# A change to a kernel

A Trainium2 kernel in raw Bass. Each change is traced through the code before it is run; then its result is given, and at the end why.

## The inputs

From the reference program:

~~~python
kernel_name = 'mk_conv_seq_d2_conv_nhwc256_4ca787'
~~~

The reference program's inputs, by name, type and shape:

~~~text
x: float32 [4, 64, 256, 256]
L0_conv_z: float32 [1, 256, 33]
L0_conv_Xw1: float32 [33, 64]
L0_conv_Xb1: float32 [64]
L0_conv_Xw2: float32 [64, 64]
L0_conv_Xb2: float32 [64]
L0_conv_Xw3: float32 [64, 64]
L0_conv_Xb3: float32 [64]
L0_conv_Xwo: float32 [64, 64]
L0_conv_Xfreq: float32 [1, 64]
L0_conv_Yw1: float32 [33, 64]
L0_conv_Yb1: float32 [64]
L0_conv_Yw2: float32 [64, 64]
L0_conv_Yb2: float32 [64]
L0_conv_Yw3: float32 [64, 64]
L0_conv_Yb3: float32 [64]
L0_conv_Ywo: float32 [64, 64]
L0_conv_Yfreq: float32 [1, 64]
L0_conv_bias: float32 [64]
L1_conv_weights: float32 [64, 256, 256]
L1_conv_gamma: float32 [64]
L1_conv_beta: float32 [64]
~~~

## The kernel

This version passes the check below.

~~~python
import math
from contextlib import ExitStack
import concourse.bass as bass
import numpy as np
from concourse import mybir
F32 = mybir.dt.float32
F32R = mybir.dt.float32r
ALU = mybir.AluOpType
ACT = mybir.ActivationFunctionType
P = 128
BLOCKS = 2
SIDE = P * BLOCKS
EMB = 33
ORDER = 64
PAD = P + SIDE
BN_EPS = 1e-5
COL_ZT, COL_W1 = 0, SIDE
COL_BIAS, COL_FREQ = COL_W1 + P, COL_W1 + P + 3
COL_W2, COL_W3, COL_WO = (COL_FREQ + 1 + i * P for i in range(3))
COL_DECAY = COL_WO + P
COL_CHAN = COL_DECAY + SIDE
ROUND_MAGIC = 1.5 * 2.0 ** 23
TWO_PI_BELOW = float(np.nextafter(np.float32(2.0 * math.pi), np.float32(0.0)))
WARM_FIRST, WARM_LAYER, WARM_TOEPLITZ = 3, 4, 28
UNROLL = 8
LOAD_AHEAD = 4
LAG_T = 1
LAG_W, LAG_U, LAG_Z, LAG_RED = 2, 2, 3, 4
LAG_MEAN = 6
LAG_SPREAD, LAG_NORM = 7, 9
LAG_LOAD_XT, LAG_LOAD_T, LAG_LOAD_W, LAG_LOAD_X = 1, 3, 3, 5
LAG_STORE = LOAD_AHEAD + LAG_NORM + 1
END_STEPS = 1
class Step:
    def __init__(self, body, place):
        self.body, self.place = body, place
    def static(self):
        return isinstance(self.body, int)
    def number(self, offset=0):
        return self.body * UNROLL + (self.place + offset)
    def channel(self, offset=0):
        return self.body * (UNROLL // 2) + (self.place // 2 + offset)
    def trail(self, lag):
        return Step(self.body, self.place - lag)
    def first_of_channel(self):
        return self.place % 2 == 0
    def half(self):
        return self.place % 2
    def slot(self, n):
        return self.place % n
    def ring(self, n):
        return self.place // 2 % n
    def turn(self, n):
        return self.body * (UNROLL // (2 * n)) + (self.place // 2 // n + 1)
def run_steps(engine, pairs, fill, last_lag, stage):
    for s in range(fill):
        stage(Step(s // UNROLL, s % UNROLL))
    with engine.Fori(fill // UNROLL, pairs // UNROLL) as body:
        for place in range(UNROLL):
            stage(Step(body, place))
    for s in range(pairs, pairs + last_lag + 1):
        stage(Step(s // UNROLL, s % UNROLL))
def build(nc, x, xt, wt, params, out):
    CH, IMGS = xt.shape[0], xt.shape[2]
    PAIR = IMGS // 2
    PAIRS = CH * 2
    assert IMGS == 4 and PAIRS % UNROLL == 0
    GROUPS = IMGS * BLOCKS
    XR = 4
    NPARAM = params.shape[1]
    def active(st):
        return not st.static() or 0 <= st.number() < PAIRS
    def starts(st):
        return st.first_of_channel() and active(st)
    def ending(st, count):
        return st.static() and PAIRS - count <= st.number() < PAIRS
    def second_pair(st):
        return st.static() and st.number() == 1
    def wait(eng, sem, st, offset):
        if not st.static() or st.number(offset) > 0:
            eng.wait_ge(sem, st.number(offset))
    def wait_chan(eng, sem, st, offset):
        if not st.static() or st.channel(offset) > 0:
            eng.wait_ge(sem, st.channel(offset))
    with ExitStack() as ctx:
        def sb(name, shape, dt=F32):
            return ctx.enter_context(nc.sbuf_tensor(name, shape, dt))
        def ps(name, shape):
            return ctx.enter_context(nc.psum_tensor(name, shape, F32))
        def sem(name):
            return ctx.enter_context(nc.semaphore(name))
        pad_dram = nc.dram_tensor("filters_padded", [2, CH, PAD], F32, kind="Internal")
        par = sb("par", [P, NPARAM])
        freq_turns = sb("freq_turns", [P, 1])
        ones = sb("ones", [P, P], F32R)
        minus_half = sb("minus_half", [P, 1])
        xt_sb = sb("xt_sb", [P, XR, IMGS, BLOCKS, SIDE])
        x_sb = sb("x_sb", [P, 4, BLOCKS, PAIR, SIDE])
        xh = sb("xh", [P, 4, PAIR, BLOCKS, SIDE], F32R)
        xl = sb("xl", [P, 4, PAIR, BLOCKS, SIDE], F32R)
        toep_whole = sb("toep_whole", [P, XR, 2, SIDE])
        toep = sb("toep", [P, 2, 2, 2, SIDE], F32R)
        uh = sb("uh", [P, 2, BLOCKS, PAIR, SIDE], F32R)
        ul = sb("ul", [P, 2, BLOCKS, PAIR, SIDE], F32R)
        z_sb = sb("z_sb", [P, XR, 2, BLOCKS, PAIR, SIDE])
        out_sb = sb("out_sb", [P, 2, BLOCKS, PAIR, SIDE])
        zh = sb("zh", [P, 2, BLOCKS, PAIR, SIDE], F32R)
        zl = sb("zl", [P, 2, BLOCKS, PAIR, SIDE], F32R)
        w_sb = sb("w_sb", [P, 2, BLOCKS, SIDE])
        wh = sb("wh", [P, 2, BLOCKS, SIDE], F32R)
        wl = sb("wl", [P, 2, BLOCKS, SIDE], F32R)
        products = sb("products", [P, 2, BLOCKS, PAIR, SIDE], mybir.dt.bfloat16)
        red = sb("red", [P, XR, GROUPS])
        stat = sb("stat", [P, XR, GROUPS, 6])
        mv = sb("mv", [P, XR, 2])
        dev = sb("dev", [P, XR, 1])
        moment = sb("moment", [P, XR, 1])
        to_average = sb("to_average", [P, XR, 4], F32R)
        averages = sb("averages", [P, XR, 2])
        veps = sb("veps", [P, XR, 1])
        rstd = sb("rstd", [P, XR, 1])
        gain = sb("gain", [P, XR, 1])
        spacer = sb("spacer", [P, 1])
        centred = sb("centred", [P, XR, GROUPS])
        shift0 = sb("shift0", [P, XR, GROUPS])
        shift = sb("shift", [P, XR, GROUPS])
        early = [z_sb[:, i].rearrange("p c k b w -> p (c k b w)") for i in range(XR)]
        filt = early[2][:, 0:PAD]
        arg, turns, part, hid = (early[3][:, i * SIDE:(i + 1) * SIDE] for i in range(4))
        ps_u = ps("ps_u", [P, BLOCKS, PAIR, SIDE])
        ps_z = ps("ps_z", [P, BLOCKS, PAIR, SIDE])
        ps_c = ps("ps_c", [P, BLOCKS, PAIR, SIDE])
        ps_avg = ps("ps_avg", [P, 4])
        first_landed = sem("first_landed")
        weights_landed = sem("weights_landed")
        rest_landed = sem("rest_landed")
        const_ready = sem("const_ready")
        layer_done = sem("layer_done")
        reduced = sem("reduced")
        hid_ready = sem("hid_ready")
        filt_ready = sem("filt_ready")
        filt_stored = sem("filt_stored")
        xt_landed = [sem(f"xt_landed{i}") for i in range(XR)]
        x_landed = [sem(f"x_landed{i}") for i in range(4)]
        t_landed = [sem(f"t_landed{i}") for i in range(XR)]
        w_landed = [sem(f"w_landed{i}") for i in range(2)]
        th_ready = sem("th_ready")
        tl_ready = sem("tl_ready")
        xh_ready = sem("xh_ready")
        xl_ready = sem("xl_ready")
        wh_ready = sem("wh_ready")
        wl_ready = sem("wl_ready")
        u_done = sem("u_done")
        uh_ready = sem("uh_ready")
        ul_ready = sem("ul_ready")
        y_done = sem("y_done")
        z_ready = sem("z_ready")
        zh_ready = sem("zh_ready")
        zl_ready = sem("zl_ready")
        c_done = sem("c_done")
        bn_ready = sem("bn_ready")
        red_ready = sem("red_ready")
        shifted = sem("shifted")
        mv_ready = sem("mv_ready")
        mean_high = sem("mean_high")
        mean_in = sem("mean_in")
        averaged = sem("averaged")
        averages_ready = sem("averages_ready")
        dev_ready = sem("dev_ready")
        moment_ready = sem("moment_ready")
        moment_high = sem("moment_high")
        moment_in = sem("moment_in")
        veps_ready = sem("veps_ready")
        rstd_ready = sem("rstd_ready")
        gain_ready = sem("gain_ready")
        centred_ready = sem("centred_ready")
        shift0_ready = sem("shift0_ready")
        shift_ready = sem("shift_ready")
        norm_done = sem("norm_done")
        last_done = sem("last_done")
        stored = [sem(f"stored{h}") for h in range(2)]
        def chan_value(kind, st):
            return par[:, bass.ds(st.channel(COL_CHAN + kind * CH), 1)]
        def u_bank(us):
            return ps_c if second_pair(us) else ps_u
        block = ctx.enter_context(nc.Block())
        @block.sync
        def _(sp):
            for start, end, landed in ((0, COL_W2, first_landed), (COL_W2, COL_DECAY, weights_landed),
                                       (COL_DECAY, NPARAM, rest_landed)):
                sp.dma_start(par[:, start:end], params[:, start:end]).then_inc(landed, 16)
            def load_xt(m, slot):
                sp.dma_start(xt_sb[:, slot, :, :, :].rearrange("p b k h -> p (b k h)"),
                             xt[m, :, :, :, :].rearrange("p b k h -> p (b k h)"))\
                    .then_inc(xt_landed[slot], 16)
            def load_x(m, h, slot):
                sp.dma_start(x_sb[:, slot, :, :, :].rearrange("p k b w -> p (k b w)"),
                             x[m, :, h, :, :, :].rearrange("p k b w -> p (k b w)"))\
                    .then_inc(x_landed[slot], 16)
            def load_w(m, slot):
                sp.dma_start(w_sb[:, slot, :, :].rearrange("p k w -> p (k w)"),
                             wt[m, :, :, :].rearrange("p k w -> p (k w)"))\
                    .then_inc(w_landed[slot], 16)
            def load_toeplitz(m, slot):
                src = bass.AP(pad_dram, m * PAD + 1, [[1, P], [CH * PAD, 2], [1, SIDE]])
                sp.dma_start(toep_whole[:, slot, :, :], src).then_inc(t_landed[slot], 16)
            load_xt(0, 0)
            load_w(0, 0)
            load_xt(1, 1)
            sp.wait_ge(filt_ready, 1)
            sp.dma_start(pad_dram[:, :, :].rearrange("f c n -> (f c) n"), filt[:, :])\
                .then_inc(filt_stored, 16)
            sp.wait_ge(filt_stored, 16)
            def stage(st):
                done = st.trail(LAG_STORE)
                if active(done):
                    m, h = done.channel(), done.half()
                    normed = z_sb[:, done.ring(XR), h] if ending(done, 4) else out_sb[:, h]
                    if ending(done, 3):
                        sp.wait_ge(last_done, done.number() - (PAIRS - 3) + 1)
                    else:
                        wait(sp, norm_done, done, 1)
                    sp.dma_start(out[m, :, h, :, :, :].rearrange("p k b w -> p (k b w)"),
                                 normed.rearrange("p k b w -> p (k b w)"))\
                        .then_inc(stored[h], 16)
                ts = st.trail(LAG_LOAD_T)
                if starts(ts):
                    wait(sp, u_done, ts, -2 * XR + 2)
                    load_toeplitz(ts.channel(), ts.ring(XR))
                ws = st.trail(LAG_LOAD_W)
                if starts(ws) and not (ws.static() and ws.channel() < 1):
                    wait_chan(sp, wl_ready, ws, -1)
                    load_w(ws.channel(), ws.ring(2))
                xs = st.trail(LAG_LOAD_X)
                if active(xs):
                    wait(sp, z_ready, xs, -3)
                    load_x(xs.channel(), xs.half(), xs.slot(4))
                ts = st.trail(LAG_LOAD_XT)
                if starts(ts) and not (ts.static() and ts.channel() < 2):
                    wait(sp, u_done, ts, -2 * XR + 2)
                    load_xt(ts.channel(), ts.ring(XR))
            run_steps(sp, PAIRS, 2 * UNROLL, LAG_STORE, stage)
            for h in range(2):
                sp.wait_ge(stored[h], 16 * CH)
        @block.gpsimd
        def _(pool):
            nc.gpsimd.memset(filt[:, 0:P], 0.0).then_inc(const_ready, 1)
            nc.gpsimd.memset(ones[:, :].bitcast(F32), 1.0 / P).then_inc(const_ready, 1)
            nc.gpsimd.memset(minus_half[:, :], -0.5).then_inc(const_ready, 1)
            nc.gpsimd.memset(to_average[:, :, :].bitcast(F32), 0.0).then_inc(const_ready, 1)
            pool.wait_ge(const_ready, 4)
            def stage(st):
                co = st.trail(LAG_NORM)
                if starts(co):
                    r = co.ring(XR)
                    wait_chan(pool, veps_ready, co, 2)
                    nc.gpsimd.tensor_tensor(rstd[:, r], veps[:, r], minus_half[:, :], ALU.pow)\
                        .then_inc(rstd_ready, 1)
                    wait_chan(pool, rstd_ready, co, 1)
                    nc.gpsimd.tensor_tensor(gain[:, r], rstd[:, r], chan_value(1, co), ALU.mult)\
                        .then_inc(gain_ready, 1)
                    wait_chan(pool, averages_ready, co, 1 + ending(co, 4) + ending(co, 2))
                    nc.gpsimd.tensor_tensor(centred[:, r], red[:, r],
                                            averages[:, r, 0:1].broadcast_to([P, GROUPS]), ALU.subtract)\
                        .then_inc(centred_ready, 1)
                    wait_chan(pool, gain_ready, co, 1)
                    wait_chan(pool, centred_ready, co, 1)
                    nc.gpsimd.tensor_tensor(shift0[:, r], centred[:, r],
                                            gain[:, r].broadcast_to([P, GROUPS]), ALU.mult)\
                        .then_inc(shift0_ready, 1)
                    wait_chan(pool, shift0_ready, co, 1)
                    nc.gpsimd.tensor_tensor(shift[:, r], shift0[:, r],
                                            chan_value(2, co).broadcast_to([P, GROUPS]), ALU.add)\
                        .then_inc(shift_ready, 1)
                if active(st):
                    wait(pool, xh_ready, st, 1)
                    r, h = st.ring(XR), st.half()
                    nc.gpsimd.tensor_tensor(xl[:, st.slot(4)], xt_sb[:, r, PAIR * h:PAIR * (h + 1)],
                                            xh[:, st.slot(4)].bitcast(F32), ALU.subtract)\
                        .then_inc(xl_ready, 1)
                ws = st.trail(LAG_W)
                if starts(ws):
                    r = ws.ring(2)
                    wait_chan(pool, wh_ready, ws, 1)
                    nc.gpsimd.tensor_tensor(wl[:, r], w_sb[:, r], wh[:, r].bitcast(F32),
                                            ALU.subtract).then_inc(wl_ready, 1)
                zs = st.trail(LAG_Z)
                if active(zs) and not ending(zs, 2):
                    wait(pool, zh_ready, zs, 1)
                    r, h = zs.ring(XR), zs.half()
                    nc.gpsimd.tensor_tensor(zl[:, zs.slot(2)], z_sb[:, r, h],
                                            zh[:, zs.slot(2)].bitcast(F32), ALU.subtract)\
                        .then_inc(zl_ready, 1)
            run_steps(pool, PAIRS, 2 * UNROLL, LAG_NORM + 1, stage)
        @block.scalar
        def _(act):
            for layer in range(3):
                act.wait_ge(reduced, 3 * layer + 4)
                nc.scalar.activation(hid[:, :], part[:, :], ACT.Sin, scale=TWO_PI_BELOW)\
                    .then_inc(hid_ready, 1)
            def stage(st):
                if active(st):
                    r, h = st.ring(XR), st.half()
                    if h == 0:
                        act.wait_ge(xt_landed[r], st.turn(XR) * 16)
                    wait(act, u_done, st, -3)
                    nc.scalar.activation(xh[:, st.slot(4)], xt_sb[:, r, PAIR * h:PAIR * (h + 1)],
                                         ACT.Copy).then_inc(xh_ready, 1)
                ts = st.trail(LAG_T)
                if starts(ts):
                    r = ts.ring(XR)
                    act.wait_ge(t_landed[r], ts.turn(XR) * 16)
                    wait(act, y_done, ts, -2)
                    nc.scalar.activation(toep[:, ts.ring(2), :, 0], toep_whole[:, r], ACT.Copy)\
                        .then_inc(th_ready, 1)
                ws = st.trail(LAG_W)
                if starts(ws):
                    r = ws.ring(2)
                    act.wait_ge(w_landed[r], ws.turn(2) * 16)
                    wait(act, c_done, ws, -2)
                    nc.scalar.activation(wh[:, r], w_sb[:, r], ACT.Copy).then_inc(wh_ready, 1)
                us = st.trail(LAG_U)
                if active(us):
                    wait(act, u_done, us, 1)
                    wait(act, y_done, us, -1)
                    nc.scalar.activation(uh[:, us.slot(2)], u_bank(us)[:, :, :, :], ACT.Copy)\
                        .then_inc(uh_ready, 1)
                no = st.trail(LAG_NORM)
                if active(no) and not ending(no, 3):
                    if no.first_of_channel():
                        wait_chan(act, shift_ready, no, 1)
                    r, h = no.ring(XR), no.half()
                    to = out_sb[:, h]
                    if ending(no, 4):
                        to = z_sb[:, r, h]
                    elif not no.static() or no.channel() > 0:
                        act.wait_ge(stored[h], no.channel() * 16)
                    for k in range(BLOCKS):
                        for b in range(PAIR):
                            g = (h * BLOCKS + k) * PAIR + b
                            last = nc.scalar.activation(to[:, k, b], z_sb[:, r, h, k, b], ACT.Identity,
                                                        bias=shift[:, r, g:g + 1], scale=gain[:, r])
                    last.then_inc(norm_done, 1)
                zs = st.trail(LAG_Z)
                if active(zs):
                    wait(act, z_ready, zs, 1)
                    wait(act, c_done, zs, -1)
                    r, h = zs.ring(XR), zs.half()
                    nc.scalar.activation(zh[:, zs.slot(2)], z_sb[:, r, h],
                                         ACT.Copy).then_inc(zh_ready, 1)
            run_steps(act, PAIRS, 2 * UNROLL, LAG_NORM, stage)
        @block.tensor
        def _(pe):
            def mm(o, a, b, start, stop):
                return nc.tensor.matmul(o, a, b, start=start, stop=stop)
            def keep_warm(count):
                for _ in range(count):
                    mm(ps_c[:, 0], ones[:, :], ones[:, :].unsqueeze(1).broadcast_to([P, SIDE * PAIR // P, P]), True, True)
            pe.wait_ge(const_ready, 4)
            keep_warm(WARM_FIRST)
            pe.wait_ge(first_landed, 16)
            mm(ps_u[:, 0, 0, :], par[0:EMB, COL_W1:COL_W1 + P], par[0:EMB, COL_ZT:COL_ZT + SIDE],
               True, True).then_inc(layer_done, 1)
            pe.wait_ge(weights_landed, 16)
            for layer, col in enumerate((COL_W2, COL_W3, COL_WO)):
                keep_warm(WARM_LAYER)
                pe.wait_ge(hid_ready, layer + 1)
                mm(ps_u[:, 0, 0, :], par[:, col:col + P], hid[:, :], True, True).then_inc(layer_done, 1)
            pe.wait_ge(filt_ready, 1)
            keep_warm(WARM_TOEPLITZ)
            def product_y(zs):
                wait(pe, ul_ready, zs, 1)
                wait(pe, z_ready, zs, 0)
                s, t = zs.slot(2), zs.ring(2)
                for a in range(BLOCKS):
                    for h in range(a + 1):
                        cols = slice(P * (a - h), P * (a - h + 1))
                        t_h, t_l = toep[:, t, 0, 0, cols], toep[:, t, 0, 1, cols]
                        mm(ps_z[:, a], t_h, uh[:, s, h], h == 0, False)
                        mm(ps_z[:, a], t_h, ul[:, s, h], False, False)
                        last = mm(ps_z[:, a], t_l, uh[:, s, h], False, h == a)
                last.then_inc(y_done, 1)
            def product_c(cs, bank):
                wait_chan(pe, wl_ready, cs, 1)
                wait(pe, zl_ready, cs, 1)
                s, w = cs.slot(2), cs.ring(2)
                for a in range(BLOCKS):
                    for k in range(BLOCKS):
                        w_h, w_l = wh[:, w, k, P * a:P * (a + 1)], wl[:, w, k, P * a:P * (a + 1)]
                        mm(bank[:, a], w_h, zh[:, s, k], k == 0, False)
                        mm(bank[:, a], w_h, zl[:, s, k], False, False)
                        last = mm(bank[:, a], w_l, zh[:, s, k], False, k == BLOCKS - 1)
                last.then_inc(c_done, 1)
            def average(slot):
                mm(ps_avg[:, :], ones[:, :], to_average[:, slot], True, True).then_inc(averaged, 1)
            def stage(st):
                us = st.trail(LAG_U)
                if active(us):
                    r, t = us.ring(XR), us.ring(2)
                    if us.first_of_channel():
                        wait_chan(pe, tl_ready, us, 1)
                    wait(pe, xl_ready, us, 1)
                    if not second_pair(us):
                        wait(pe, ul_ready, us, 0)
                    s = us.slot(4)
                    for h in range(BLOCKS):
                        rows = slice(P * h, P * (h + 1))
                        for b in range(PAIR):
                            o = u_bank(us)[:, h, b, :]
                            mm(o, xh[:, s, b, 0, rows], toep[:, t, 1, 0, :], True, False)
                            mm(o, xh[:, s, b, 0, rows], toep[:, t, 1, 1, :], False, False)
                            mm(o, xl[:, s, b, 0, rows], toep[:, t, 1, 0, :], False, False)
                            last = mm(o[:, P:SIDE], xt_sb[:, r, PAIR * us.half() + b, 1, rows],
                                      toep_whole[:, r, 1, 0:P], False, True)
                    last.then_inc(u_done, 1)
                zs = st.trail(LAG_Z)
                if active(zs):
                    product_y(zs)
                cs = st.trail(LAG_RED)
                if active(cs):
                    wait(pe, red_ready, cs, 0)
                    product_c(cs, ps_c)
                ms = st.trail(LAG_MEAN)
                if starts(ms):
                    wait_chan(pe, mean_in, ms, 1)
                    wait_chan(pe, moment_in, ms, 0)
                    wait_chan(pe, averages_ready, ms, 0)
                    average(ms.ring(XR))
            run_steps(pe, PAIRS, UNROLL, END_STEPS, stage)
            end = [Step(0, i) for i in range(PAIRS - 2, PAIRS)]
            product_y(end[1])
            pe.wait_ge(moment_in, CH - 2)
            pe.wait_ge(averages_ready, CH - 2)
            average((CH - 2) % XR)
            pe.wait_ge(red_ready, PAIRS - 2)
            product_c(end[0], ps_c)
            product_c(end[1], ps_u)
            for i, channel in enumerate((CH - 2, CH - 1)):
                pe.wait_ge(mean_in, channel + 1)
                pe.wait_ge(averages_ready, CH - 1 + 2 * i)
                average(channel % XR)
                pe.wait_ge(moment_in, channel + 1)
                pe.wait_ge(averages_ready, CH + 2 * i)
                average((channel + 1) % XR)
        @block.vector
        def _(dve):
            dve.wait_ge(first_landed, 16)
            nc.vector.tensor_scalar(freq_turns[:, :], par[:, COL_FREQ:COL_FREQ + 1], 1.0 / (2.0 * math.pi),
                                    None, ALU.mult).then_inc(reduced, 1)
            for layer in range(3):
                dve.wait_ge(layer_done, layer + 1)
                dve.wait_ge(reduced, 3 * layer + 1)
                nc.vector.tensor_scalar(arg[:, :], ps_u[:, 0, 0, :],
                                        par[:, COL_BIAS + layer:COL_BIAS + layer + 1],
                                        freq_turns[:, 0:1], ALU.add, ALU.mult).then_inc(reduced, 1)
                dve.wait_ge(reduced, 3 * layer + 2)
                nc.vector.tensor_scalar(turns[:, :], arg[:, :], ROUND_MAGIC, ROUND_MAGIC,
                                        ALU.add, ALU.subtract).then_inc(reduced, 1)
                dve.wait_ge(reduced, 3 * layer + 3)
                if layer > 0:
                    dve.wait_ge(hid_ready, layer)
                nc.vector.tensor_tensor(part[:, :], arg[:, :], turns[:, :], ALU.subtract)\
                    .then_inc(reduced, 1)
            dve.wait_ge(layer_done, 4)
            dve.wait_ge(rest_landed, 16)
            dve.wait_ge(const_ready, 4)
            nc.vector.tensor_tensor(filt[:, P:PAD], ps_u[:, 0, 0, :], par[:, COL_DECAY:COL_DECAY + SIDE],
                                    ALU.mult).then_inc(filt_ready, 1)
            def read_averages(slot):
                nc.vector.tensor_reduce(averages[:, slot].unsqueeze(2),
                                        ps_avg[:, :].rearrange("p (q h) -> p q h", h=2),
                                        mybir.AxisListType.X, ALU.add).then_inc(averages_ready, 1)
            def add_epsilon(slot):
                nc.vector.tensor_scalar(veps[:, (slot - 1) % XR], averages[:, slot, 1:2], BN_EPS, None,
                                        ALU.add).then_inc(veps_ready, 1)
            def second_moment(vs):
                r, after = vs.ring(XR), (vs.ring(XR) + 1) % XR
                nc.vector.tensor_scalar(dev[:, r], mv[:, r, 0:1], averages[:, r, 0:1], None,
                                        ALU.subtract).then_inc(dev_ready, 1)
                wait_chan(dve, dev_ready, vs, 1)
                nc.vector.scalar_tensor_tensor(out=moment[:, r], in0=dev[:, r], scalar=dev[:, r],
                                               in1=mv[:, r, 1:2], op0=ALU.mult, op1=ALU.add)\
                    .then_inc(moment_ready, 1)
                wait_chan(dve, moment_ready, vs, 1)
                nc.vector.tensor_copy(to_average[:, after, 2:3], moment[:, r]).then_inc(moment_high, 1)
                wait_chan(dve, moment_high, vs, 1)
                nc.vector.tensor_tensor(to_average[:, after, 3:4], moment[:, r],
                                        to_average[:, after, 2:3].bitcast(F32), ALU.subtract)\
                    .then_inc(moment_in, 1)
            def mean_of_partition(ms):
                r = ms.ring(XR)
                wait(dve, red_ready, ms, 2)
                wait(dve, bn_ready, ms, 2)
                means = stat[:, r].rearrange("p g (h s) -> p g h s", h=2)[:, :, :, 1]
                nc.vector.tensor_tensor(
                    means, means,
                    red[:, r].unsqueeze(2).broadcast_to([P, GROUPS, 2]),
                    ALU.add).then_inc(shifted, 1)
                wait_chan(dve, shifted, ms, 1)
                nc.vector.memset(spacer[:, :], 0.0)
                nc.vector.bn_aggr(mv[:, r], stat[:, r].rearrange("p g s -> p (g s)"))\
                    .then_inc(mv_ready, 1)
                wait_chan(dve, mv_ready, ms, 1)
                nc.vector.tensor_copy(to_average[:, r, 0:1], mv[:, r, 0:1]).then_inc(mean_high, 1)
                wait_chan(dve, mean_high, ms, 1)
                nc.vector.tensor_tensor(to_average[:, r, 1:2], mv[:, r, 0:1],
                                        to_average[:, r, 0:1].bitcast(F32), ALU.subtract)\
                    .then_inc(mean_in, 1)
            def whole_z(zs):
                r, h = zs.ring(XR), zs.half()
                dve.wait_ge(x_landed[zs.slot(4)], zs.turn(2) * 16)
                wait(dve, norm_done, zs, 1 - 2 * XR)
                wait(dve, y_done, zs, 1)
                nc.vector.scalar_tensor_tensor(
                    out=z_sb[:, r, h].rearrange("p k b w -> p (k b w)"),
                    in0=x_sb[:, zs.slot(4)].rearrange("p k b w -> p (k b w)"),
                    scalar=chan_value(0, zs), in1=ps_z[:, :, :, :].rearrange("p k b w -> p (k b w)"),
                    op0=ALU.mult, op1=ALU.add).then_inc(z_ready, 1)
            def low_z(zs):
                wait(dve, zh_ready, zs, 1)
                wait(dve, zl_ready, zs, 0)
                nc.vector.tensor_tensor(zl[:, zs.slot(2)], z_sb[:, zs.ring(XR), zs.half()],
                                        zh[:, zs.slot(2)].bitcast(F32), ALU.subtract)\
                    .then_inc(zl_ready, 1)
            def reduce_rows(cs, bank):
                r, h = cs.ring(XR), cs.half()
                wait(dve, c_done, cs, 1)
                for k in range(BLOCKS):
                    for b in range(PAIR):
                        g = (h * BLOCKS + k) * PAIR + b
                        last = nc.vector.tensor_tensor_reduce(
                            products[:, cs.slot(2), k, b], z_sb[:, r, h, k, b], bank[:, k, b],
                            1.0 / math.sqrt(SIDE), 0.0, ALU.mult, ALU.add, red[:, r, g:g + 1])
                last.then_inc(red_ready, 1)
            def statistics(zs):
                wait(dve, z_ready, zs, 1)
                r, h = zs.ring(XR), zs.half()
                for k in range(BLOCKS):
                    for b in range(PAIR):
                        last = nc.vector.bn_stats(stat[:, r, (h * BLOCKS + k) * PAIR + b],
                                                  z_sb[:, r, h, k, b])
                last.then_inc(bn_ready, 1)
            def stage(st):
                vs = st.trail(LAG_SPREAD)
                if starts(vs):
                    wait_chan(dve, averaged, vs, 1)
                    read_averages(vs.ring(XR))
                    wait_chan(dve, averages_ready, vs, 1)
                    add_epsilon(vs.ring(XR))
                    second_moment(vs)
                ts = st.trail(LAG_T)
                if starts(ts):
                    t = ts.ring(2)
                    wait_chan(dve, th_ready, ts, 1)
                    nc.vector.tensor_tensor(toep[:, t, :, 1], toep_whole[:, ts.ring(XR)],
                                            toep[:, t, :, 0].bitcast(F32), ALU.subtract)\
                        .then_inc(tl_ready, 1)
                ms = st.trail(LAG_MEAN)
                if starts(ms):
                    mean_of_partition(ms)
                us = st.trail(LAG_U)
                if active(us):
                    wait(dve, uh_ready, us, 1)
                    nc.vector.tensor_tensor(ul[:, us.slot(2)], u_bank(us)[:, :, :, :],
                                            uh[:, us.slot(2)].bitcast(F32), ALU.subtract)\
                        .then_inc(ul_ready, 1)
                zs = st.trail(LAG_Z)
                if active(zs):
                    whole_z(zs)
                cs = st.trail(LAG_RED)
                if active(cs):
                    reduce_rows(cs, ps_c)
                if active(zs) and not ending(zs, 2):
                    statistics(zs)
            run_steps(dve, PAIRS, 2 * UNROLL, END_STEPS, stage)
            end = [Step(0, i) for i in range(PAIRS - 2, PAIRS)]
            before, final = Step(0, PAIRS - 4), Step(0, PAIRS - 2)
            def next_average(count, slot):
                dve.wait_ge(averaged, count)
                read_averages(slot)
                dve.wait_ge(averages_ready, count)
            low_z(end[0])
            whole_z(end[1])
            next_average(CH - 1, before.ring(XR))
            add_epsilon(before.ring(XR))
            statistics(end[0])
            low_z(end[1])
            reduce_rows(end[0], ps_c)
            mean_of_partition(before)
            statistics(end[1])
            next_average(CH, before.ring(XR))
            second_moment(before)
            reduce_rows(end[1], ps_u)
            next_average(CH + 1, final.ring(XR))
            add_epsilon(final.ring(XR))
            mean_of_partition(final)
            next_average(CH + 2, final.ring(XR))
            second_moment(final)
            next_average(CH + 3, CH % XR)
            add_epsilon(CH % XR)
            for i in range(PAIRS - 3, PAIRS):
                r, h = i // 2 % XR, i % 2
                dve.wait_ge(shift_ready, i // 2 + 1)
                for k in range(BLOCKS):
                    for b in range(PAIR):
                        g = (h * BLOCKS + k) * PAIR + b
                        rows = z_sb[:, r, h, k, b]
                        last = nc.vector.tensor_scalar(rows, rows, gain[:, r], shift[:, r, g:g + 1],
                                                       ALU.mult, ALU.add)
                last.then_inc(last_done, 1)
def decay_rows(channels):
    t = np.linspace(0.0, 1.0, SIDE).astype(np.float32)
    deltas = np.linspace(math.log(0.01) / 1.5, math.log(0.01) / 0.3, channels).astype(np.float32)
    decay = np.exp((-t[None, :] * np.abs(deltas)[:, None]).astype(np.float32))
    return np.concatenate([decay, decay / np.float32(2 * SIDE)]).astype(np.float32)
def kernel(**inputs):
    import concourse.bacc as bacc
    from concourse.bass_utils import run_bass_kernel_spmd
    a = {k: np.asarray(v) for k, v in inputs.items()}
    x = a["x"]
    imgs, ch = x.shape[:2]
    x_in = np.ascontiguousarray(
        x.reshape(2, imgs // 2, ch, BLOCKS, P, SIDE).transpose(2, 4, 0, 3, 1, 5))
    xt_in = np.ascontiguousarray(
        x.reshape(imgs, ch, BLOCKS, P, BLOCKS, P)[:, :, :, ::-1, :, ::-1].transpose(1, 5, 0, 4, 2, 3)
    ).reshape(ch, P, imgs, BLOCKS, SIDE)
    wt_in = np.ascontiguousarray(
        a["L1_conv_weights"].reshape(ch, SIDE, BLOCKS, P).transpose(0, 3, 2, 1))
    params = np.zeros((P, COL_CHAN + 3 * ch), np.float32)
    params[0:EMB, COL_ZT:COL_ZT + SIDE] = a["L0_conv_z"][0].T
    params[0:EMB, COL_W1:COL_W1 + ORDER] = a["L0_conv_Xw1"]
    params[0:EMB, COL_W1 + ORDER:COL_W1 + P] = a["L0_conv_Yw1"]
    for col, name in ((COL_W2, "w2"), (COL_W3, "w3"), (COL_WO, "wo")):
        params[0:ORDER, col:col + ORDER] = a["L0_conv_X" + name]
        params[ORDER:P, col + ORDER:col + P] = a["L0_conv_Y" + name]
    for i, name in enumerate(("b1", "b2", "b3", "freq")):
        params[0:ORDER, COL_BIAS + i] = a["L0_conv_X" + name].reshape(-1)
        params[ORDER:P, COL_BIAS + i] = a["L0_conv_Y" + name].reshape(-1)
    params[:, COL_DECAY:COL_DECAY + SIDE] = decay_rows(ch)
    for i, name in enumerate(("L0_conv_bias", "L1_conv_gamma", "L1_conv_beta")):
        params[:, COL_CHAN + i * ch:COL_CHAN + (i + 1) * ch] = a[name][None, :]
    arrays = {"x_in": x_in, "xt_in": xt_in, "wt_in": wt_in, "params_in": params}
    nc = bacc.Bacc("TRN2", target_bir_lowering=False, num_devices=1)
    args = [nc.dram_tensor(n, v.shape, mybir.dt.from_np(v.dtype), kind="ExternalInput").ap()
            for n, v in arrays.items()]
    out = nc.dram_tensor("out", x_in.shape, F32, kind="ExternalOutput").ap()
    build(nc, *args, out)
    r = run_bass_kernel_spmd(nc, [arrays], core_ids=[0])
    y = r.results[0]["out"]
    return np.ascontiguousarray(y.transpose(2, 4, 0, 3, 1, 5)).reshape(x.shape)
~~~

## The check

Each version is built for the chip and then run in the instruction-level simulator with its race detector on. The run must end, and the outputs must be finite and agree with the reference within bounds. A version can fail by a data race, a semaphore race, a deadlock, NaN or inf, wrong values, a read of memory that it has not written, or a refusal by the build. The simulator fills memory that was never written with NaN and refuses most reads of bytes that still belong to an earlier tile.

## Change 1, to the kernel above

~~~diff
--- before.py
+++ after.py
@@ -21,7 +21,7 @@
 COL_CHAN = COL_DECAY + SIDE
 ROUND_MAGIC = 1.5 * 2.0 ** 23
 TWO_PI_BELOW = float(np.nextafter(np.float32(2.0 * math.pi), np.float32(0.0)))
-WARM_FIRST, WARM_LAYER, WARM_TOEPLITZ = 3, 4, 28
+WARM_FIRST, WARM_LAYER, WARM_TOEPLITZ = 3, 3, 28
 UNROLL = 8
 LOAD_AHEAD = 4
 LAG_T = 1
@@ -127,6 +127,7 @@
         early = [z_sb[:, i].rearrange("p c k b w -> p (c k b w)") for i in range(XR)]
         filt = early[2][:, 0:PAD]
         arg, turns, part, hid = (early[3][:, i * SIDE:(i + 1) * SIDE] for i in range(4))
+        HALVES = [slice(P * i, P * (i + 1)) for i in range(2)]
         ps_u = ps("ps_u", [P, BLOCKS, PAIR, SIDE])
         ps_z = ps("ps_z", [P, BLOCKS, PAIR, SIDE])
         ps_c = ps("ps_c", [P, BLOCKS, PAIR, SIDE])
@@ -295,9 +296,10 @@
         @block.scalar
         def _(act):
             for layer in range(3):
-                act.wait_ge(reduced, 3 * layer + 4)
-                nc.scalar.activation(hid[:, :], part[:, :], ACT.Sin, scale=TWO_PI_BELOW)\
-                    .then_inc(hid_ready, 1)
+                for i, half in enumerate(HALVES):
+                    act.wait_ge(reduced, 6 * layer + 6 + i)
+                    nc.scalar.activation(hid[:, half], part[:, half], ACT.Sin, scale=TWO_PI_BELOW)\
+                        .then_inc(hid_ready, 1)
             def stage(st):
                 if active(st):
                     r, h = st.ring(XR), st.half()
@@ -359,13 +361,16 @@
             pe.wait_ge(const_ready, 4)
             keep_warm(WARM_FIRST)
             pe.wait_ge(first_landed, 16)
-            mm(ps_u[:, 0, 0, :], par[0:EMB, COL_W1:COL_W1 + P], par[0:EMB, COL_ZT:COL_ZT + SIDE],
-               True, True).then_inc(layer_done, 1)
+            for i, half in enumerate(HALVES):
+                mm(ps_u[:, i, 0, 0:P], par[0:EMB, COL_W1:COL_W1 + P],
+                   par[0:EMB, COL_ZT + half.start:COL_ZT + half.stop], True, True).then_inc(layer_done, 1)
             pe.wait_ge(weights_landed, 16)
             for layer, col in enumerate((COL_W2, COL_W3, COL_WO)):
                 keep_warm(WARM_LAYER)
-                pe.wait_ge(hid_ready, layer + 1)
-                mm(ps_u[:, 0, 0, :], par[:, col:col + P], hid[:, :], True, True).then_inc(layer_done, 1)
+                for i, half in enumerate(HALVES):
+                    pe.wait_ge(hid_ready, 2 * layer + 1 + i)
+                    mm(ps_u[:, i, 0, 0:P], par[:, col:col + P], hid[:, half], True, True)\
+                        .then_inc(layer_done, 1)
             pe.wait_ge(filt_ready, 1)
             keep_warm(WARM_TOEPLITZ)
             def product_y(zs):
@@ -448,23 +453,27 @@
             nc.vector.tensor_scalar(freq_turns[:, :], par[:, COL_FREQ:COL_FREQ + 1], 1.0 / (2.0 * math.pi),
                                     None, ALU.mult).then_inc(reduced, 1)
             for layer in range(3):
-                dve.wait_ge(layer_done, layer + 1)
-                dve.wait_ge(reduced, 3 * layer + 1)
-                nc.vector.tensor_scalar(arg[:, :], ps_u[:, 0, 0, :],
-                                        par[:, COL_BIAS + layer:COL_BIAS + layer + 1],
-                                        freq_turns[:, 0:1], ALU.add, ALU.mult).then_inc(reduced, 1)
-                dve.wait_ge(reduced, 3 * layer + 2)
-                nc.vector.tensor_scalar(turns[:, :], arg[:, :], ROUND_MAGIC, ROUND_MAGIC,
-                                        ALU.add, ALU.subtract).then_inc(reduced, 1)
-                dve.wait_ge(reduced, 3 * layer + 3)
-                if layer > 0:
-                    dve.wait_ge(hid_ready, layer)
-                nc.vector.tensor_tensor(part[:, :], arg[:, :], turns[:, :], ALU.subtract)\
-                    .then_inc(reduced, 1)
-            dve.wait_ge(layer_done, 4)
+                for i, half in enumerate(HALVES):
+                    dve.wait_ge(layer_done, 2 * layer + 1 + i)
+                    dve.wait_ge(reduced, 6 * layer + 1 + i)
+                    nc.vector.tensor_scalar(arg[:, half], ps_u[:, i, 0, 0:P],
+                                            par[:, COL_BIAS + layer:COL_BIAS + layer + 1],
+                                            freq_turns[:, 0:1], ALU.add, ALU.mult).then_inc(reduced, 1)
+                for i, half in enumerate(HALVES):
+                    dve.wait_ge(reduced, 6 * layer + 2 + i)
+                    nc.vector.tensor_scalar(turns[:, half], arg[:, half], ROUND_MAGIC, ROUND_MAGIC,
+                                            ALU.add, ALU.subtract).then_inc(reduced, 1)
+                for i, half in enumerate(HALVES):
+                    dve.wait_ge(reduced, 6 * layer + 4 + i)
+                    if layer > 0:
+                        dve.wait_ge(hid_ready, 2 * layer - 1 + i)
+                    nc.vector.tensor_tensor(part[:, half], arg[:, half], turns[:, half], ALU.subtract)\
+                        .then_inc(reduced, 1)
+            dve.wait_ge(layer_done, 8)
             dve.wait_ge(rest_landed, 16)
             dve.wait_ge(const_ready, 4)
-            nc.vector.tensor_tensor(filt[:, P:PAD], ps_u[:, 0, 0, :], par[:, COL_DECAY:COL_DECAY + SIDE],
+            nc.vector.tensor_tensor(filt[:, P:PAD].rearrange("p (i n) -> p i n", i=2), ps_u[:, :, 0, 0:P],
+                                    par[:, COL_DECAY:COL_DECAY + SIDE].rearrange("p (i n) -> p i n", i=2),
                                     ALU.mult).then_inc(filt_ready, 1)
             def read_averages(slot):
                 nc.vector.tensor_reduce(averages[:, slot].unsqueeze(2),
~~~

### Trace

1. The hunks in order.
 - `WARM_LAYER` goes from 4 to 3: fewer dummy matmuls into `ps_c`.
 - `HALVES` is new: slices 0:128 and 128:256.
 - Scalar: each Sin becomes two, on `part`/`hid` halves, waiting on `reduced` at `6 * layer + 6 + i`; `hid_ready` rises 2 per layer.
 - Tensor: each filter matmul becomes two of 128 columns into `ps_u[:, i, 0, 0:P]`; `layer_done` rises 2 per layer; new `hid_ready` waits.
 - Vector: arg, turns and part are each done per half, with new `reduced`, `layer_done` and `hid_ready` numbers.
 - Vector: the final wait becomes 8, and `filt` is written through three-dimensional views.

2. `WARM_LAYER`. `keep_warm` writes `ps_c[:, 0]` from `ones` with start True. The count feeds no semaphore. `ones` is memset before `pe.wait_ge(const_ready, 4)`. Nothing reads these products, and the first real use of `ps_c` starts with start=True on the same tensor queue. Only time changes.

3. `HALVES`. It is bound in `build` before the engine functions, which close over it. `P` is a module constant. The loop names `i` and `half` inside the functions hide nothing used later: `st.half()` is a method, and later loops rebind `i`.

4. Do the `reduced` numbers match? Every increment comes from the vector engine. `freq_turns` gives 1. Layer 0: arg halves give 2 and 3, turns halves 4 and 5, part halves 6 and 7. Layer 1: 8 and 9, 10 and 11, 12 and 13. Layer 2 ends at 19.
 - Arg at layer 0 waits for 1 and 2: `freq_turns` is finished before its use as a scalar. At layer 2 it waits for 13 and 14, and 13 includes both layer 1 parts.
 - Turns wait for `6 * layer + 2 + i`: 2 and 3 at layer 0, exactly arg half 0 and arg half 1. Layer 1: 8 and 9, also exact.
 - Part waits for `6 * layer + 4 + i`: 4 and 5 at layer 0, 16 and 17 at layer 2, exactly the turns of that half.
 - Scalar waits for 6 and 7, then 12 and 13, then 18 and 19: exactly the part halves.
 Each read-after-write on the vector engine therefore has its own wait; the Trainium skill's VectorE page says that the drain alone does not make it safe.

5. Can a wait be met by the wrong increment, now that two may be outstanding? For `reduced` = 4, arg half 1 (value 3) and turns half 0 (value 4) may be in flight, but both run on one vector queue. The skill's PSUM page calls the ScalarE and VectorE queues strict FIFO, so the values arrive in that order. `hid_ready` likewise has only scalar increments. `layer_done` has only tensor increments from matmuls, which that page says start and complete in program order. No second source exists for any of the three.

6. `layer_done`. The first pair gives 1 and 2; the loop gives 3 and 4, 5 and 6, 7 and 8. Vector waits `2 * layer + 1 + i`: 1, 2 at layer 0; 3, 4 at layer 1; 5, 6 at layer 2. The closing wait of 8 covers the output layer. The totals agree.

7. `hid_ready`. Scalar gives 1 and 2, 3 and 4, 5 and 6. Tensor waits `2 * layer + 1 + i`: 1, 2; 3, 4; 5, 6. Each matmul half reads only `hid[:, half]`, the half just counted. Every column is written before that read.

8. Overwrites in the reused scratch.
 - `part[:, half]` at layer 1 waits for `hid_ready` 1 or 2, at layer 2 for 3 or 4: exactly the Sin that last read that half.
 - `hid[:, half]` at layer 1 is rewritten after `reduced` 12 + i. That follows arg half i of layer 1, which waited for `layer_done` 3 + i, the matmul that read the half.
 - `turns` at layer 1 waits for 8 or more, past the parts (6, 7) that read it. `arg` at layer 1 waits for 7, past both parts.
 These orders are carried by the semaphores.

9. Does splitting create a bank conflict in `ps_u`? The shape is [128, 2, 2, 256] in fp32, 4096 bytes per partition: index `i` moves 2048 bytes, one bank. Half 0 lies in one bank and half 1 in the next. While vector reads half 0 for arg, tensor may still write half 1: a different bank. The next write to bank i waits for `hid_ready` `2 * layer + 1 + i`, behind part i, turns i and arg i, so the read of bank i has finished. Start=True in one bank clears written-bits there only. A warm matmul during these reads goes to `ps_c`, another two banks. Had both halves shared a bank, the write of half 1 would have met the read of half 0; the `i` index in `ps_u[:, i, 0, 0:P]` prevents it.

10. Deadlock, by hand: matmul pair → arg 0, arg 1 → turns 0, 1 → part 0, 1 → Sin 0, 1 → next pair. In layer 1, part 0 needs `hid_ready` 1, long past. Tensor issues half 0 and then half 1; scalar reaches Sin 1 without waiting on tensor. No wait looks forward in the chain.

11. Operands. `ps_u[:, i, 0, 0:P]` is [128, 128]; `lhsT` is [33, 128] and `rhs` [33, 128] at columns 0:128 and 128:256 of `COL_ZT`. In the loop K is 128. Output is 512 bytes in one bank. The activations are [128, 128] in SBUF. All are fp32.

12. The last multiply. `filt[:, P:PAD]` is 256 contiguous columns, viewed as [128, 2, 128]; `ps_u[:, :, 0, 0:P]` is [128, 2, 128] with steps 512 and 1; the decay view is [128, 2, 128]. The shapes agree, and there is one PSUM input and one SBUF input. Column i*128+n holds half i, element n, in all three, so the filter order is kept. `layer_done` 8 makes both banks finished, and `filt` is read by the store after `filt_ready`.

13. What follows the prologue? Tensor waits for `filt_ready` 1 before its first `u` product overwrites `ps_u`, so the multiply's read of both banks is over. `early[3]` is later `z_sb` slot 3, written by vector; `layer_done` 8 precedes it and implies the last Sin and the last read of `hid`. No removed wait leaves a gap.

14. Weighing: no count, bank, shape or overwrite fails. The riskiest new access is vector reading `ps_u[:, 0, 0, 0:P]` while tensor still fills half 1; it closes by the bank index `i` and by `dve.wait_ge(layer_done, 2 * layer + 1 + i)`. The forecast is that the version passes.

Verdict before the run: it passes the check (chance of passing: 94 in 100).

### Result

The version passed the check.

## Why change 1 passed

A near version failed with a data race:

~~~text
PsumBankConflict: PSUM bank conflict (core 0): DVE READ(ps_u) and the earlier PE WRITE(ps_u) both use PSUM bank 0, partitions 0-31, and nothing orders them: the earlier instruction is PE instruction #5 and engine DVE is only synchronized with PE instructions through #4.
Prior Instruction I-1197 :  PE Matmult out=[dt.float32@ps_u_set+128:[[1024, 128], [1, 128]]] in=[dt.float32@par_set+128:[[1220, 33], [1, 128]], dt.float32@par_set+256:[[1220, 33], [1, 128]]] start_tensor_calc=True stop_tensor_calc=True tile_size=(64, 128) tile_position=(0, 0)  update:S[layer_done]++1
[cut]
~~~

From that version to this one:

~~~diff
--- before.py
+++ after.py
@@ -362,6 +362,6 @@
             keep_warm(WARM_FIRST)
             pe.wait_ge(first_landed, 16)
-            for half in HALVES:
-                mm(ps_u[:, 0, 0, half], par[0:EMB, COL_W1:COL_W1 + P],
+            for i, half in enumerate(HALVES):
+                mm(ps_u[:, i, 0, 0:P], par[0:EMB, COL_W1:COL_W1 + P],
                    par[0:EMB, COL_ZT + half.start:COL_ZT + half.stop], True, True).then_inc(layer_done, 1)
             pe.wait_ge(weights_landed, 16)
@@ -370,5 +370,5 @@
                 for i, half in enumerate(HALVES):
                     pe.wait_ge(hid_ready, 2 * layer + 1 + i)
-                    mm(ps_u[:, 0, 0, half], par[:, col:col + P], hid[:, half], True, True)\
+                    mm(ps_u[:, i, 0, 0:P], par[:, col:col + P], hid[:, half], True, True)\
                         .then_inc(layer_done, 1)
             pe.wait_ge(filt_ready, 1)
@@ -457,5 +457,5 @@
                     dve.wait_ge(layer_done, 2 * layer + 1 + i)
                     dve.wait_ge(reduced, 6 * layer + 1 + i)
-                    nc.vector.tensor_scalar(arg[:, half], ps_u[:, 0, 0, half],
+                    nc.vector.tensor_scalar(arg[:, half], ps_u[:, i, 0, 0:P],
                                             par[:, COL_BIAS + layer:COL_BIAS + layer + 1],
                                             freq_turns[:, 0:1], ALU.add, ALU.mult).then_inc(reduced, 1)
@@ -473,5 +473,6 @@
             dve.wait_ge(rest_landed, 16)
             dve.wait_ge(const_ready, 4)
-            nc.vector.tensor_tensor(filt[:, P:PAD], ps_u[:, 0, 0, :], par[:, COL_DECAY:COL_DECAY + SIDE],
+            nc.vector.tensor_tensor(filt[:, P:PAD].rearrange("p (i n) -> p i n", i=2), ps_u[:, :, 0, 0:P],
+                                    par[:, COL_DECAY:COL_DECAY + SIDE].rearrange("p (i n) -> p i n", i=2),
                                     ALU.mult).then_inc(filt_ready, 1)
             def read_averages(slot):
~~~

The filter matmuls are now two per layer, and the vector engine reads half 0 as soon as `layer_done` counts it, while the tensor engine may still be writing half 1. The line that keeps this right is `mm(ps_u[:, i, 0, 0:P], ...)`. `ps_u` is [128, 2, 2, 256] in fp32, so index `i` moves 512 elements, 2048 bytes, which is one PSUM bank. Half 0 and half 1 lie in different banks, and `dve.wait_ge(layer_done, 2 * layer + 1 + i)` covers the bank being read.

The near version wrote `ps_u[:, 0, 0, half]`: both halves in one bank. Its message names a DVE read of `ps_u` against PE instruction #5, with the vector engine synchronized only through #4. Three warm matmuls come first, so #4 and #5 are likely the two first-layer halves; the printed K of 33 and `layer_done` update fit. The columns were disjoint, yet the bank was shared.

The rule is in the message and on the PSUM page: two engines must not use one bank and quadrant at once, whatever the address. Bank reuse in the next layer is held by `pe.wait_ge(hid_ready, 2 * layer + 1 + i)`, which follows the vector read through part and Sin.

On a chip. No chip run of this version is shown, and a pass in the simulator leaves that open.

The trace in hindsight. The forecast was right. Step 9 decided it: it computed the 2048-byte step of `i`, placed the halves in two banks, and named the collision that the near version then showed. Recounted: `reduced` ends at 19, `layer_done` at 8, `hid_ready` at 6; the waits of steps 4, 6 and 7 agree. Step 8's `hid` chain holds: arg half i of layer 1 waits for `layer_done` 3 + i, the matmul that read that half. The pass leaves no doubt open in the simulator.

To carry over. When a PSUM result is split so that one engine reads the first part while the tensor engine writes the next, check that the parts lie in different banks: disjoint columns of one bank still collide.
